# A change to a kernel

A Trainium2 kernel in raw Bass. Each change is traced through the code before it is run; then its result is given, and at the end why.

## The inputs

From the reference program:

~~~python
kernel_name = 'mk_macaron_d1_jaxref_r4_18c11b'
_drawn_inputs = setup_inputs
def setup_inputs(seed: int=0):
    np.random.seed(seed)
    _w = jnp.asarray
    def _L0_attn_setup():
        import jax, jax.numpy as jnp
        import numpy as np
        import math
        E, N, K, R = (256, 16, 4, 64)
        B, L = (2, 512)
        key = jax.random.key(seed)
        ks = jax.random.split(key, 8)
        gn = lambda k, sh, sc: jax.random.normal(k, sh, dtype=jnp.float32) * sc
        W_z = gn(ks[0], (E, E), E ** (-0.5))
        W_params = gn(ks[1], (R + 2 * N, E), E ** (-0.5))
        conv_w = gn(ks[2], (E, 1, K), 0.5)
        dt_std = R ** (-0.5) * 0.1
        W_dt = jax.random.uniform(ks[3], (E, R), jnp.float32, -dt_std, dt_std)
        b_dt = jnp.full((E,), math.log(math.expm1(0.001)), dtype=jnp.float32)
        A_log = jnp.tile(jnp.log(jnp.arange(1, N + 1, dtype=jnp.float32))[None, :], (E, 1))
        D = jnp.ones((E,), dtype=jnp.float32)
        W_out = gn(ks[4], (E, E), E ** (-0.5))
        x = jax.random.normal(ks[5], (B, L, E), dtype=jnp.float32)
        return dict(x=x, W_z=W_z, W_params=W_params, conv_w=conv_w, W_dt=W_dt, b_dt=b_dt, A_log=A_log, D=D, W_out=W_out)
    _L0_attn_in = _L0_attn_setup()
    def _L0_ffn_setup():
        import jax, jax.numpy as jnp
        import numpy as np
        DIM = 256
        HIDDEN = 768
        SCALE = 1.0 / 127.0
        def _dequant(w_int, dtype):
            return w_int.astype(dtype) * jnp.asarray(SCALE, dtype)
        key = jax.random.key(seed)
        k_x, k_g, k_u, k_d = jax.random.split(key, 4)
        x = jax.random.normal(k_x, (4, 512, DIM), dtype=jnp.float32)
        w_gate = jax.random.randint(k_g, (HIDDEN, DIM), -127, 128, dtype=jnp.int32)
        w_up = jax.random.randint(k_u, (HIDDEN, DIM), -127, 128, dtype=jnp.int32)
        w_down = jax.random.randint(k_d, (DIM, HIDDEN), -127, 128, dtype=jnp.int32)
        return {'x': x, 'w_gate': w_gate, 'w_up': w_up, 'w_down': w_down}
    _L0_ffn_in = _L0_ffn_setup()
    _d = {'L0_attn_x': _L0_attn_in['x'], 'L0_attn_W_z': _L0_attn_in['W_z'], 'L0_attn_W_params': _L0_attn_in['W_params'], 'L0_attn_conv_w': _L0_attn_in['conv_w'], 'L0_attn_W_dt': _L0_attn_in['W_dt'], 'L0_attn_b_dt': _L0_attn_in['b_dt'], 'L0_attn_A_log': _L0_attn_in['A_log'], 'L0_attn_D': _L0_attn_in['D'], 'L0_attn_W_out': _L0_attn_in['W_out'], 'L0_ffn_w_gate': _L0_ffn_in['w_gate'], 'L0_ffn_w_up': _L0_ffn_in['w_up'], 'L0_ffn_w_down': _L0_ffn_in['w_down']}
    _x0 = _d['L0_attn_x']
    _d['L0_attn_x'] = jax.random.normal(jax.random.fold_in(jax.random.key(seed), 1), (16, 1024, 256), dtype=_x0.dtype)
    del _x0
    return _d
def setup_inputs(seed=0):
    import zlib
    import numpy as np
    out = dict(_drawn_inputs(seed))
    spreads = {'L0_attn_b_dt': (-6.907255172729492, 0.6), 'L0_attn_D': (1.0, 0.6)}
    factors = {'L0_attn_W_z': 8.0,
     'L0_attn_W_params': 8.0,
     'L0_attn_conv_w': 8.0,
     'L0_attn_W_dt': 8.0,
     'L0_attn_A_log': 8.0,
     'L0_attn_W_out': 8.0}
    for name, (base, spread) in spreads.items():
        noise = np.random.default_rng([zlib.crc32(name.encode()), seed]).standard_normal(out[name].shape)
        drawn = base * np.exp(spread * noise) if base else spread * noise
        out[name] = jnp.asarray(drawn.astype(out[name].dtype))
    for name, factor in factors.items():
        out[name] = (out[name] * factor).astype(out[name].dtype)
    return out
~~~

## The kernel

This version passes the check below. Parts that the changes do not touch are left out, as marked.

~~~python
from contextlib import ExitStack
import numpy as np
import concourse.bass as bass
from concourse import mybir
ALU = mybir.AluOpType
ACT = mybir.ActivationFunctionType
AX_X = mybir.AxisListType.X
F32 = mybir.dt.float32
F32R = mybir.dt.float32r
F16 = mybir.dt.float16
I32 = mybir.dt.int32
P = 128
B, L, E = 16, 1024, 256
HID = 768
N, KW, R = 16, 4, 64
EH = E // P
CH = 512
NC = L // CH
TJ = CH // P
HM = HID // P
AHEAD, DECAYS = 2, 4
HIDS = 3
TANHS = 4
BANKS = 6
EPS = 1e-5
A_MIN = 1e-5
XS = 1024.0
Q = 127.0
GATE_HALF = 0.5 / (XS * Q)
H_SCALE = 0.25 / (XS * Q) ** 2
OUT_SCALE = 1.0 / Q
C_ROW, CD_ROW = 64, 96
PROWS = CD_ROW + N
LOOP_FROM, LOOP_TO = 2, 14
def steps(b):
    ssm, ffn1, ffn2, ln1 = 0 <= b < B, 0 <= b + 1 < B, 0 <= b - 1 < B, 1 <= b + 2 < B
    at = {q: [] for q in range(2 * N + 4)}
    def put(q, *ev):
        at[q].append(ev)
    def rows(q, lag, f, bt, c):
        put(q, "ln", f, bt, c)
        put(q, "lr", f, bt, c)
        put(q + lag, "lx", f, bt, c)
    def turned(q, f, bt, c):
        put(q, "T", f, bt, c)
        put(q, "Te", f, bt, c)
        if f != 2:
            put(q + 1, "Tl", f, bt, c)
    def hidden(f, bt, q0):
        for c in range(NC):
            for m in range(HM):
                q = q0 + c * (HM + 1) + m
                put(q, "gu", f, bt, c, m)
                put(q, "th", "gu", f, bt, c, m)
                put(q + 1, "sh", f, bt, c, m)
                put(q + 2, "hi", f, bt, c, m)
                put(q + 2, "lo", f, bt, c, m)
    def down(f, bt, c, q):
        for jp in range(2):
            put(q, "dn", f, bt, c, jp)
            put(q + 1, "rs", f, bt, c, jp)
    out = []
    if b == -1:
        for c in range(NC):
            out += [("ld", 0, c)] + [(k, 1, 0, c) for k in ("ln", "lr", "lx", "T", "Te", "Tl")]
    if ffn2:
        put(2, "gate", b - 1)
        for jp in range(2 * NC):
            put(3, "op", b - 1, jp)
            put(4, "ra", b - 1, jp)
        down(2, b - 1, 0, 22)
        down(2, b - 1, 1, 29)
        rows(6, 1, 3, b - 1, 0)
        turned(9, 3, b - 1, 0)
        rows(12, 1, 3, b - 1, 1)
        turned(15, 3, b - 1, 1)
    if ffn1:
        down(1, b + 1, 0, 8)
        down(1, b + 1, 1, 15)
        rows(10, 1, 2, b + 1, 0)
        turned(12, 2, b + 1, 0)
        rows(16, 1, 2, b + 1, 1)
        turned(18, 2, b + 1, 1)
        for c in range(NC):
            put(19, "pm", b + 1, c)
            put(20, "pe", b + 1, c)
        put(21, "pl", b + 1)
        for c in range(NC):
            for h in range(EH):
                put(20 + c, "cv", b + 1, h, c)
                put(20 + c, "th", "cv", b + 1, h, c)
                put(21 + c, "us", b + 1, h, c)
        put(23, "u0", b + 1)
        for h in range(EH):
            for kind, q in (("dt", 22), ("da", 22), ("dl", 23), ("dp", 24), ("df", 25)):
                for c in range(NC):
                    put(q + 2 * h, kind, b + 1, h, c)
        put(28, "dt0", b + 1)
        for h in range(EH):
            for c in range(NC):
                put(25 + h, "rm", b + 1, h, c)
                put(26 + h, "ai", b + 1, h, c)
    if ln1:
        for c in range(NC):
            put(17, "ld", b + 2, c)
        rows(21, 1, 1, b + 2, 0)
        turned(24, 1, b + 2, 0)
        rows(27, 1, 1, b + 2, 1)
        turned(30, 1, b + 2, 1)
    if ssm:
        for c in range(NC):
            for h in range(EH):
                put(4 + c, "z", b, h, c)
                put(4 + c, "th", "z", b, h, c)
                put(5 + c, "zs", b, h, c)
    if ffn1:
        hidden(1, b + 1, 0)
    if ffn2:
        hidden(2, b - 1, 14)
    for q in range(2 * N + 4):
        row, slot = (b, q + AHEAD) if q + AHEAD < 2 * N else (b + 1, q + AHEAD - 2 * N)
        if q < 2 * N and 0 <= row < B:
            out.append(("ex", row, slot // EH, slot % EH))
        if ssm and q < 2 * N:
            out.append(("scan", b, q // EH, q % EH))
        out += at[q]
        if ssm and q < 2 * N:
            if q:
                out.append(("cm", b, (q - 1) // EH, (q - 1) % EH))
            if q % EH == 0:
                out.append(("bc", b, q // EH))
        if ssm and q == 2 * N - 1:
            out.append(("cm", b, N - 1, EH - 1))
    if ffn1:
        for h in range(EH):
            out.append(("d", b + 1, h))
    if ffn2:
        for c in range(NC):
            out.append(("st", b - 1, c))
    return out
class Counts:
    def __init__(self):
        self.at, self.bank, self.prev, self.total, self.was = {}, {}, {}, {}, {}
        last = {}
        self.slope = {}
        count, jobs, order = {}, 0, {}
        for b in range(-1, B + 1):
            for ev in steps(b):
                kind = ev[0]
                if kind == "T" and ev[1] != 2:
                    self.was[ev] = last.get(("gu", ev[3]))
                elif kind == "hi":
                    self.was[ev] = last.get("dn")
                elif kind == "lx":
                    self.was[ev] = last.get("T")
                if kind in ("lx", "T"):
                    assert last.get("row", "T") != kind, "rows are normalised and transposed in turns"
                    last["row"] = kind
                if kind == "gu":
                    last["gu", ev[3]] = ev + ("up",)
                elif kind == "dn":
                    last["dn"] = ev
                elif kind == "T":
                    last["T"] = ev + (EH - 1,)
                for job in self.jobs(ev):
                    k = jobs % BANKS
                    self.bank[job] = k
                    self.at["ready", job] = self.at["free", job] = (k, jobs // BANKS + 1)
                    jobs += 1
                for sem, n in self.increments(ev):
                    for i in range(n):
                        count[sem] = count.get(sem, 0) + 1
                    self.at[sem, ev] = (sem, count[sem])
                    before = order.setdefault(sem, [])
                    self.prev[sem, ev] = list(before[-TANHS:])
                    before.append(ev)
            self.total[b] = dict(count, jobs=jobs)
        one, two = self.total[LOOP_FROM - 1], self.total[LOOP_FROM + 1]
        self.slope = {s: two[s] - one[s] for s in two if s != "jobs"}
        assert (two["jobs"] - one["jobs"]) % BANKS == 0
        self.bank_slope = (two["jobs"] - one["jobs"]) // BANKS
    @staticmethod
    def jobs(ev):
        kind = ev[0]
        if kind == "gu":
            return [ev + ("gate",), ev + ("up",)]
        if kind == "T":
            return [ev + (h,) for h in range(EH)]
        return [ev] if kind in ("dn", "op", "z", "pm", "cv", "dt", "rm") else []
    @staticmethod
    def increments(ev):
        kind = ev[0]
        if kind == "ln":
            return [("stats", 1), ("meanvar", 1)]
        if kind == "Te":
            return [("xhi", EH)] if ev[1] != 2 else []
        if kind == "cm":
            return [("weighted", 1), ("summed", 1)]
        one = {"bc": "c_spread", "gate": "gated", "pe": "c_high", "u0": "u_first", "dt0": "dt_first", "ai": "acc_begun",
               "d": "du", "da": "sp_exp", "dl": "sp_ln", "dp": "sp_sum", "df": "sp_added", "th": "tanh", "hi": "hi",
               "lo": "lo", "lr": "rstd", "lx": "normed", "ex": "decay", "scan": "scanned"}
        if kind in one:
            return [(one[kind], {"gate": EH, "da": 2, "dp": 3, "lr": 4}.get(kind, 1))]
        if kind in ("ld", "st"):
            return [(f"{kind}{ev[2]}", 16)]
        return []
def macaron_kernel(nc, x, W_z, W_params, conv_w, W_dt, b_dt, A_log, D, W_out, w_gate, w_up, w_down, out):
    K = Counts()
    with ExitStack() as ctx:
        def sb(name, shape, dt=F32):
            return ctx.enter_context(nc.sbuf_tensor(name, shape, dt))
        def sem(name):
            return ctx.enter_context(nc.semaphore(name))
        x_in = sb("x_in", [P, NC * TJ, E])
        x_mid = [sb(f"x_mid{i}", [P, NC * TJ, E]) for i in range(2)]
        x_fin = sb("x_fin", [P, NC * TJ, E])
        normed = sb("normed", [P, TJ, E])
        stats = sb("stats", [P, 2, TJ, 6])
# ... lines 219 to 225 left out
        hid = sb("hid", [P, HIDS, CH])
        hid_hi = sb("hid_hi", [P, HM, CH], F16)
        hid_lo = sb("hid_lo", [P, HM, CH], F16)
        zs = sb("zs", [P, EH, L])
        u = [sb(f"u{i}", [P, EH, 2 + L]) for i in range(2)]
        du = sb("du", [P, EH, L])
        dt = [sb(f"dt{i}", [P, EH, 1 + L]) for i in range(2)]
        params = sb("params", [P, L])
        c_parts = [sb(f"c_parts{i}", [P, L], F32R) for i in range(2)]
# ... lines 235 to 241 left out
        wu_t = sb("wu_t", [P, EH, HID], F16)
        wd_t = sb("wd_t", [P, HM, E], F16)
        wz_t = sb("wz_t", [P, EH, E])
        wp_t = sb("wp_t", [P, EH, PROWS])
# ... lines 246 to 262 left out
        flat = ring[:].rearrange("p s n -> p (s n)")
        st_g = flat[:, 0:HM * E]
        st_u = flat[:, HM * E:2 * HM * E]
        st_d = flat[:, 2 * HM * E:3 * HM * E]
        o = 3 * HM * E
        st_z, st_o = flat[:, o:o + EH * E], flat[:, o + EH * E:o + 2 * EH * E]
        o += 2 * EH * E
        st_p, st_dt = flat[:, o:o + E], flat[:, o + E:o + E + EH * R]
        work = [ctx.enter_context(nc.psum_tensor(f"work{i}", [P, CH], F32)) for i in range(BANKS)]
        c_bank = ctx.enter_context(nc.psum_tensor("c_bank", [P, L], F32))
        ready = [sem(f"bank_ready{i}") for i in range(BANKS)]
        free = [sem(f"bank_free{i}") for i in range(BANKS)]
        S = {s: sem(s) for s in K.slope}
        w_landed, w_set, w_turned, w_kept = sem("w_landed"), sem("w_set"), sem("w_turned"), sem("w_kept")
        s_ident, s_exp, s_set, s_flag, s_fix = sem("s_ident"), sem("s_exp"), sem("s_set"), sem("s_flag"), sem("s_fix")
        def wait(eng, what, step, turn, less=0, apart=False):
            if (what, step) not in K.at:
                return
            s, n = K.at[what, step]
            n -= less
            if what in ("ready", "free"):
                s, slope = (ready if what == "ready" else free)[s], K.bank_slope
            else:
                s, slope = S[s], K.slope[s]
            if turn is not None:
                n = eng.to_reg(turn * slope + n) if apart else turn * slope + n
                if apart:
                    eng.wait_ge(s_set, 1)
            eng.wait_ge(s, n)
        def wait_before(eng, what, step, back, turn):
            before = K.prev[what, step]
            if len(before) >= back:
                wait(eng, what, before[-back], turn)
        def bank(job):
            return work[K.bank[job]]
        def done(job):
            return ready[K.bank[job]]
        def freed(job):
            return free[K.bank[job]]
        def parts(eng, part):
            for b in range(-1, LOOP_FROM):
                part(b, None)
            with eng.Fori(0, (LOOP_TO - LOOP_FROM) // 2) as turn:
                for b in (LOOP_FROM, LOOP_FROM + 1):
                    part(b, turn)
            for b in range(LOOP_TO, B + 1):
                part(b, None)
        def row(b, turn):
            return b if turn is None else turn * 2 + b
        weight_loads = 13
        groups = 8 + 3 + 1 + 1 + 1 + 1 + 1
        block = ctx.enter_context(nc.Block())
        @block.sync
        def _(sp):
            for dst, src in (
                (st_g.bitcast(I32).rearrange("p (m e) -> p m e", m=HM), w_gate.rearrange("(m p) e -> p m e", p=P)),
                (st_u.bitcast(I32).rearrange("p (m e) -> p m e", m=HM), w_up.rearrange("(m p) e -> p m e", p=P)),
                (st_d.bitcast(I32).rearrange("p (h k) -> p h k", h=EH), w_down.rearrange("(h p) k -> p h k", p=P)),
                (st_z.rearrange("p (h e) -> p h e", h=EH), W_z.rearrange("(h p) e -> p h e", p=P)),
# ... lines 322 to 331 left out
            def part(b, turn):
                for ev in steps(b):
                    if ev[0] == "ld":
                        _, bt, c = ev
                        wait(sp, "free", ("dn", 1, bt - 1, c, 1), turn)
                        src = x[row(bt, turn)].rearrange("(c j p) e -> c p j e", c=NC, p=P)[c]
                        sp.dma_start(x_in[:, c * TJ:(c + 1) * TJ, :], src).then_inc(S[f"ld{c}"], 16)
                    elif ev[0] == "st":
                        _, bt, c = ev
                        wait(sp, "free", ("dn", 2, bt, c, 1), turn)
                        dst = out[row(bt, turn)].rearrange("(c j p) e -> c p j e", c=NC, p=P)[c]
                        sp.dma_start(dst, x_fin[:, c * TJ:(c + 1) * TJ, :]).then_inc(S[f"st{c}"], 16)
            parts(sp, part)
            for c in range(NC):
                sp.wait_ge(S[f"st{c}"], 16 * B)
        @block.tensor
        def _(pe):
# ... lines 349 to 351 left out
            def turn_group(blocks):
                nonlocal n
                if n >= BANKS:
                    pe.wait_ge(w_kept, n - BANKS + 1)
                for i, src in enumerate(blocks):
                    k, m = src.shape
                    last = pe.transpose(work[n % BANKS][0:m, i * P:i * P + k], src, ident[0:k, 0:k])
                last.then_inc(w_turned, 1)
                n += 1
            for w in (st_g, st_u):
                for k in range(EH):
                    for m0 in (0, 4):
                        turn_group([w[:, m * E + k * P:m * E + (k + 1) * P] for m in range(m0, min(m0 + 4, HM))])
            for m0 in range(0, HM, 2):
                turn_group([st_d[:, h * HID + m * P:h * HID + (m + 1) * P] for m in (m0, m0 + 1) for h in range(EH)])
            for w in (st_z, st_o):
# ... lines 368 to 376 left out
            def part(b, turn):
                def take(job):
                    s, n = K.at["free", job]
                    if n > 1:
                        n -= 1
                        pe.wait_ge(free[s], n if turn is None else turn * K.bank_slope + n)
                    return bank(job)
                for ev in steps(b):
                    kind = ev[0]
                    if kind == "T":
                        wait(pe, "normed", ("lx",) + ev[1:], turn)
                        for h in range(EH):
                            job = ev + (h,)
# ... lines 390 to 392 left out
                            last.then_inc(done(job), 1)
                    elif kind == "gu":
                        _, f, bt, c, m = ev
                        wait(pe, "free", ("T", 1 if f == 1 else 3, bt, c, EH - 1), turn)
                        for w, name in ((wg_t, "gate"), (wu_t, "up")):
                            job = ev + (name,)
                            dst = take(job)
                            for k in range(EH):
                                for i, part_ in enumerate((xt_hi[c], xt_lo[c])):
                                    last = pe.matmul(dst[:], w[:, k, m * P:(m + 1) * P], part_[:, k, :],
                                                     start=(k == 0 and i == 0), stop=(k == EH - 1 and i == 1))
                            last.then_inc(done(job), 1)
                    elif kind == "dn":
                        _, f, bt, c, jp = ev
                        wait(pe, "lo", ("lo", f, bt, c, HM - 1), turn)
                        dst = take(ev)
                        for j in range(2):
                            t = (2 * jp + j) * P
                            for m in range(HM):
                                for i, part_ in enumerate((hid_hi, hid_lo)):
                                    last = pe.matmul(dst[:, j * E:(j + 1) * E], part_[:, m, t:t + P], wd_t[:, m, :],
                                                     start=(m == 0 and i == 0), stop=(m == HM - 1 and i == 1))
                        last.then_inc(done(ev), 1)
                    elif kind == "op":
                        _, bt, jp = ev
                        wait(pe, "gated", ("gate", bt), turn)
                        dst = take(ev)
                        for j in range(2):
# ... lines 421 to 463 left out
                    elif kind == "bc":
                        _, bt, s = ev
                        wait(pe, "free", ("pm", bt, NC - 1), turn)
                        if s:
                            wait(pe, "weighted", ("cm", bt, s - 1, EH - 1), turn)
                        else:
                            wait(pe, "weighted", ("cm", bt - 1, N - 1, EH - 1), turn)
                        for c in range(NC):
                            last = pe.matmul(c_bank[:, c * CH:(c + 1) * CH], pick[C_ROW:P, s:s + 1].to_broadcast([P - C_ROW, P]),
# ... lines 473 to 476 left out
        def _(act):
# ... lines 478 to 481 left out
            def part(b, turn):
                for ev in steps(b):
                    kind = ev[0]
                    if kind == "lx":
# ... lines 486 to 488 left out
                        wait(act, "ready", K.was[ev], turn)
                        wait(act, "rstd", ("lr",) + ev[1:], turn)
                        for j in range(TJ):
                            last = nc.scalar.activation(normed[:, j, :], src[:, c * TJ + j, :], ACT.Identity,
                                                        bias=shift[:, slot, j:j + 1], scale=rstd[:, slot, j:j + 1])
                        last.then_inc(S["normed"], 1)
                    elif kind == "Te":
                        _, f, bt, c = ev
                        for h in range(EH):
                            job = ("T", f, bt, c, h)
                            wait(act, "ready", job, turn)
                            if f == 2:
                                if h == 0:
                                    wait(act, "ready", ("z", bt - 1, EH - 1, NC - 1), turn)
                                nc.scalar.activation(xt[:, h, KW - 1 + c * CH:KW - 1 + (c + 1) * CH], bank(job)[:],
                                                     ACT.Copy).then_inc(freed(job), 1)
# ... lines 505 to 508 left out
                    elif kind == "th":
# ... lines 510 to 512 left out
                        if len(before) == TANHS:
                            was = before[0][1:]
                            wait(act, "free", was + ("gate",) if was[0] == "gu" else was, turn)
                        slot = K.at["tanh", ev][1] % TANHS
                        nc.scalar.activation(tanh[:, slot, :], bank(job)[:], ACT.Tanh,
                                             scale=GATE_HALF if ev[1] == "gu" else 0.5).then_inc(S["tanh"], 1)
                    elif kind == "hi":
                        _, f, bt, c, m = ev
                        wait(act, "free", ("gu",) + ev[1:] + ("up",), turn)
                        if m == 0:
                            wait(act, "ready", K.was[ev], turn)
                        slot = K.at["hi", ev][1] % HIDS
                        nc.scalar.activation(hid_hi[:, m, :], hid[:, slot, :], ACT.Copy).then_inc(S["hi"], 1)
                    elif kind == "pe":
                        _, bt, c = ev
                        job = ("pm", bt, c)
                        wait(act, "ready", job, turn)
                        wait(act, "ready", ("rm", bt - 1, EH - 1, c), turn)
                        wait(act, "c_spread", ("bc", bt - 2, N - 1), turn)
                        src, t = bank(job), slice(c * CH, (c + 1) * CH)
                        nc.scalar.activation(params[0:R, t], src[0:R, :], ACT.Copy)
# ... lines 534 to 537 left out
                    elif kind == "da":
                        _, bt, h, c = ev
                        job = ("dt",) + ev[1:]
                        wait(act, "ready", job, turn)
                        wait(act, "scanned", ("scan", bt - 2, N - 1, EH - 1), turn)
                        y = dt[bt % 2][:, h, 1 + c * CH:1 + (c + 1) * CH]
                        nc.scalar.activation(y, bank(job)[:], ACT.Abs).then_inc(S["sp_exp"], 1)
                        wait(act, "sp_added", ("df", bt, h - 1, c) if h else ("df", bt - 1, EH - 1, c), turn)
                        nc.scalar.activation(sp_r[:, c, :], bank(job)[:], ACT.Relu).then_inc(freed(job), 1)
                        wait(act, "sp_exp", ev, turn, less=1)
                        nc.scalar.activation(y, y, ACT.Exp, scale=-1.0).then_inc(S["sp_exp"], 1)
                    elif kind == "dl":
                        _, bt, h, c = ev
                        wait(act, "sp_exp", ("da", bt, h, c), turn)
                        wait(act, "sp_sum", ("dp", bt, h - 1, c) if h else ("dp", bt - 1, EH - 1, c), turn)
                        nc.scalar.activation(sp_l[:, c, :], dt[bt % 2][:, h, 1 + c * CH:1 + (c + 1) * CH], ACT.Ln,
                                             bias=1.0).then_inc(S["sp_ln"], 1)
                    elif kind == "ex":
                        _, bt, s, h = ev
                        if s == 0 and h == 0:
                            wait(act, "dt_first", ("dt0", bt), turn)
                        before = K.prev["decay", ev]
                        if len(before) >= DECAYS:
                            wait(act, "scanned", ("scan",) + before[-DECAYS][1:], turn)
                        slot = K.at["decay", ev][1] % DECAYS
                        nc.scalar.activation(decay[:, slot, :], dt[bt % 2][:, h, 0:L], ACT.Exp,
# ... lines 564 to 566 left out
        def _(pool):
# ... lines 568 to 573 left out
            def part(b, turn):
                for ev in steps(b):
                    kind = ev[0]
                    if kind == "lr":
# ... lines 578 to 581 left out
                        if len(before) >= 2:
                            wait(pool, "normed", ("lx",) + before[-2][1:], turn)
                        wait(pool, "meanvar", ("ln",) + ev[1:], turn)
                        nc.gpsimd.tensor_tensor(r, meanvar[:, slot, :, 1], eps[:], ALU.add).then_inc(S["rstd"], 1)
                        wait(pool, "rstd", ev, turn, less=3)
                        nc.gpsimd.tensor_tensor(r, r, minus_half[:], ALU.pow).then_inc(S["rstd"], 1)
                        wait(pool, "rstd", ev, turn, less=2)
                        nc.gpsimd.tensor_tensor(shift[:, slot, :], meanvar[:, slot, :, 0], r, ALU.mult).then_inc(S["rstd"], 1)
                        wait(pool, "rstd", ev, turn, less=1, apart=True)
                        nc.gpsimd.tensor_scalar(shift[:, slot, :], shift[:, slot, :], -1.0, None, ALU.mult).then_inc(S["rstd"], 1)
                    elif kind == "lo":
                        m = ev[4]
                        wait(pool, "hi", ("hi",) + ev[1:], turn)
                        slot = K.at["lo", ev][1] % HIDS
                        nc.gpsimd.tensor_tensor(hid_lo[:, m, :], hid[:, slot, :], hid_hi[:, m, :],
                                                ALU.subtract).then_inc(S["lo"], 1)
                    elif kind == "dp":
                        _, bt, h, c = ev
                        y = dt[bt % 2][:, h, 1 + c * CH:1 + (c + 1) * CH]
                        wait_before(pool, "sp_sum", ev, 1, turn)
                        wait(pool, "sp_ln", ("dl", bt, h, c), turn, apart=True)
                        nc.gpsimd.tensor_scalar(sp_v[:], y, 1.0, 1.0, ALU.add, ALU.subtract).then_inc(S["sp_sum"], 1)
                        wait(pool, "sp_sum", ev, turn, less=2)
# ... lines 605 to 607 left out
                    elif kind == "cm":
                        _, bt, s, h = ev
                        if s == 0 and h == 0:
                            wait(pool, "acc_begun", ("ai", bt, EH - 1, NC - 1), turn)
                        wait(pool, "weighted", ev, turn)
                        wait_before(pool, "summed", ev, 2, turn)
# ... lines 614 to 616 left out
                    elif kind == "d":
                        _, bt, h = ev
                        if h == 0:
                            wait(pool, "u_first", ("u0", bt), turn)
                        wait(pool, "scanned", ("scan", bt - 1, N - 1, h), turn)
                        nc.gpsimd.tensor_tensor(du[:, h, :], u[bt % 2][:, h, 1:1 + L], u[bt % 2][:, h, 0:L],
                                                ALU.subtract).then_inc(S["du"], 1)
            parts(pool, part)
        @block.vector
        def _(dve):
            own = 0
            def then(ins):
                nonlocal own
                own += 1
                ins.then_inc(w_set, 1)
                dve.wait_ge(w_set, own)
# ... lines 633 to 660 left out
            def keep(copies):
                nonlocal n
                dve.wait_ge(w_turned, n + 1)
                for dst, src in copies(work[n % BANKS]):
                    last = nc.vector.tensor_copy(dst, src)
                last.then_inc(w_kept, 1)
                n += 1
# ... lines 668 to 686 left out
            def program(with_tiny):
                def part(b, turn):
                    for ev in steps(b):
                        kind = ev[0]
                        if kind == "ln":
# ... lines 692 to 694 left out
                            if f == 1:
                                wait(dve, f"ld{c}", ("ld", bt, c), turn)
                            elif f == 2:
                                wait(dve, "free", ("dn", 1, bt, c, 1), turn)
                            else:
                                wait(dve, "free", ("op", bt, 2 * c + 1), turn)
                            before = K.prev["meanvar", ev]
                            if len(before) >= 2:
                                wait(dve, "normed", ("lx",) + before[-2][1:], turn)
                            for j in range(TJ):
                                last = nc.vector.bn_stats(stats[:, slot, j, :], src[:, c * TJ + j, :])
# ... lines 706 to 710 left out
                        elif kind == "Tl":
                            _, f, bt, c = ev
                            for h in range(EH):
                                job = ("T",) + ev[1:] + (h,)
                                if h == 0:
                                    wait(dve, "xhi", ("Te",) + ev[1:], turn)
                                nc.vector.scalar_tensor_tensor(xt_lo[c][:, h, :], bank(job)[:], XS, xt_hi[c][:, h, :],
                                                               ALU.mult, ALU.subtract).then_inc(freed(job), 1)
                        elif kind == "sh":
                            gu = ("gu",) + ev[1:]
                            wait(dve, "tanh", ("th",) + gu, turn)
                            i = K.at["lo", ("lo",) + ev[1:]][1] % HIDS
                            wait_before(dve, "lo", ("lo",) + ev[1:], HIDS, turn)
                            nc.vector.scalar_tensor_tensor(hid[:, i, :], tanh[:, K.at["tanh", ("th",) + gu][1] % TANHS, :], 1.0,
                                                           bank(gu + ("gate",))[:], ALU.add,
                                                           ALU.mult).then_inc(freed(gu + ("gate",)), 1)
                            wait(dve, "free", gu + ("gate",), turn)
                            wait(dve, "ready", gu + ("up",), turn)
                            nc.vector.scalar_tensor_tensor(hid[:, i, :], hid[:, i, :], H_SCALE, bank(gu + ("up",))[:],
                                                           ALU.mult, ALU.mult).then_inc(freed(gu + ("up",)), 1)
                        elif kind == "rs":
                            _, f, bt, c, jp = ev
# ... lines 733 to 739 left out
                        elif kind == "ra":
                            _, bt, jp = ev
                            job = ("op", bt, jp)
                            t = slice(2 * jp, 2 * jp + 2)
                            wait(dve, f"st{jp // 2}", ("st", bt - 1, jp // 2), turn)
                            wait(dve, "ready", job, turn)
                            nc.vector.tensor_tensor(
                                x_fin[:, t, :].rearrange("p j e -> p (j e)"), bank(job)[:],
                                x_mid[bt % 2][:, t, :].rearrange("p j e -> p (j e)"), ALU.add).then_inc(freed(job), 1)
                        elif kind == "gate":
                            _, bt = ev
                            wait(dve, "summed", ("cm", bt, N - 1, EH - 1), turn)
                            for h in range(EH):
                                nc.vector.scalar_tensor_tensor(acc[bt % 2][:, h, :], acc[bt % 2][:, h, :], 0.25, zs[:, h, :],
                                                               ALU.mult, ALU.mult).then_inc(S["gated"], 1)
                        elif kind == "zs":
                            _, bt, h, c = ev
                            job = ("z",) + ev[1:]
                            wait(dve, "tanh", ("th",) + job, turn)
                            wait(dve, "gated", ("gate", bt - 1), turn)
                            nc.vector.scalar_tensor_tensor(zs[:, h, c * CH:(c + 1) * CH], tanh[:, K.at["tanh", ("th",) + job][1] % TANHS, :], 1.0,
                                                           bank(job)[:], ALU.add, ALU.mult).then_inc(freed(job), 1)
# ... lines 762 to 769 left out
                        elif kind == "us":
                            _, bt, h, c = ev
                            job = ("cv",) + ev[1:]
                            wait(dve, "tanh", ("th",) + job, turn)
                            wait(dve, "du", ("d", bt - 2, EH - 1), turn)
                            nc.vector.scalar_tensor_tensor(u[bt % 2][:, h, 2 + c * CH:2 + (c + 1) * CH],
                                                           tanh[:, K.at["tanh", ("th",) + job][1] % TANHS, :], 1.0, bank(job)[:],
                                                           ALU.add, ALU.mult).then_inc(freed(job), 1)
                        elif kind == "u0":
                            _, bt = ev
                            wait(dve, "free", ("cv", bt, EH - 1, 0), turn)
                            nc.vector.tensor_copy(u[bt % 2][:, :, 1:2], u[bt % 2][:, :, 2:3]).then_inc(S["u_first"], 1)
                        elif kind == "df":
                            _, bt, h, c = ev
                            y = dt[bt % 2][:, h, 1 + c * CH:1 + (c + 1) * CH]
                            wait(dve, "free", ("dt",) + ev[1:], turn)
                            wait(dve, "sp_sum", ("dp",) + ev[1:], turn)
                            nc.vector.tensor_tensor(y, sp_r[:, c, :], y, ALU.add).then_inc(S["sp_added"], 1)
                        elif kind == "dt0":
                            _, bt = ev
                            for h in range(EH):
                                wait(dve, "sp_added", ("df", bt, h, 0), turn)
                            nc.vector.tensor_copy(dt[bt % 2][:, :, 0:1], dt[bt % 2][:, :, 1:2]).then_inc(S["dt_first"], 1)
                        elif kind == "ai":
                            _, bt, h, c = ev
                            job = ("rm",) + ev[1:]
                            t = acc[bt % 2][:, h, c * CH:(c + 1) * CH]
                            wait(dve, "ready", job, turn)
                            wait(dve, "u_first", ("u0", bt), turn)
                            nc.vector.tensor_tensor(t, bank(job)[:], u[bt % 2][:, h, 1 + c * CH:1 + (c + 1) * CH],
                                                    ALU.mult).then_inc(freed(job), 1)
# ... lines 801 to 803 left out
                        elif kind == "scan":
                            _, bt, s, h = ev
                            i, a = K.at["scanned", ev][1] % 2, K.at["decay", ("ex",) + ev[1:]][1] % DECAYS
                            if s == 0:
                                wait(dve, "du", ("d", bt, h), turn)
                            wait(dve, "decay", ("ex",) + ev[1:], turn)
                            was = K.prev["scanned", ev][-2:]
                            if len(was) == 2:
                                wait(dve, "weighted", ("cm",) + was[0][1:], turn)
                            scan = nc.vector.tensor_tensor_scan(g[:, i, :], du[:, h, :], decay[:, a, :], 0.0, ALU.add, ALU.mult)
                            if not with_tiny:
                                scan.then_inc(S["scanned"], 1)
                                continue
                            _, k = K.at["scanned", ev]
                            at = 4 * (k - 1) if turn is None else turn * (4 * K.slope["scanned"]) + 4 * (k - 1)
                            scan.then_inc(s_fix, 1)
                            if len(was) == 2:
                                wait(dve, "summed", ("cm",) + was[0][1:], turn)
                            v = cg[:, i, :]
                            nc.vector.scalar_tensor_tensor(v, dt[bt % 2][:, h, 0:L], tiny[:, h, s:s + 1], u[bt % 2][:, h, 1:1 + L],
                                                           ALU.mult, ALU.mult).then_inc(s_fix, 1)
                            dve.wait_ge(s_fix, at + 2)
                            nc.vector.tensor_tensor_scan(v, decay[:, a, :], v, 0.0, ALU.mult, ALU.add).then_inc(s_fix, 1)
                            dve.wait_ge(s_fix, at + 3)
                            nc.vector.tensor_scalar(g[:, i, :], g[:, i, :], kept[:, h, s:s + 1], None, ALU.mult).then_inc(s_fix, 1)
                            dve.wait_ge(s_fix, at + 4)
                            nc.vector.tensor_tensor(g[:, i, :], g[:, i, :], v, ALU.add).then_inc(S["scanned"], 1)
                        elif kind == "cm":
                            _, bt, s, h = ev
                            i = K.at["weighted", ev][1] % 2
                            wait(dve, "scanned", ("scan",) + ev[1:], turn)
                            wait(dve, "c_spread", ("bc", bt, s), turn)
                            was = K.prev["weighted", ev][-2:]
                            if len(was) == 2:
# ... lines 838 to 845 left out
INS = ("L0_attn_x", "L0_attn_W_z", "L0_attn_W_params", "L0_attn_conv_w", "L0_attn_W_dt", "L0_attn_b_dt", "L0_attn_A_log",
       "L0_attn_D", "L0_attn_W_out", "L0_ffn_w_gate", "L0_ffn_w_up", "L0_ffn_w_down")
def kernel(**inputs):
    import concourse.bacc as bacc
    from concourse.bass_utils import run_bass_kernel_spmd
    nc = bacc.Bacc("TRN2", target_bir_lowering=False, num_devices=1, dynamic_dma_scratch_size=1024)
    arrays, args = {}, []
    for name in INS:
        a = np.ascontiguousarray(inputs[name])
        arrays[name] = a
        args.append(nc.dram_tensor(name, a.shape, mybir.dt.from_np(a.dtype), kind="ExternalInput").ap())
    out = nc.dram_tensor("out", (B, L, E), F32, kind="ExternalOutput").ap()
    macaron_kernel(nc, *args, out)
    return run_bass_kernel_spmd(nc, [arrays], core_ids=[0]).results[0]["out"]
~~~

## The check

Each version is built for the chip and then run in the instruction-level simulator with its race detector on. The run must end, and the outputs must be finite and agree with the reference within bounds. A version can fail by a data race, a semaphore race, a deadlock, NaN or inf, wrong values, a read of memory that it has not written, or a refusal by the build. The simulator fills memory that was never written with NaN and refuses most reads of bytes that still belong to an earlier tile.

## Change 1, to the kernel above

~~~diff
--- before.py
+++ after.py
@@ -32,112 +32,96 @@
 C_ROW, CD_ROW = 64, 96
 PROWS = CD_ROW + N
 LOOP_FROM, LOOP_TO = 2, 14
+AT = {
+    "gate": [2], "op": [3, 3.1, 3.2, 3.3], "ra": [4, 4.1, 4.2, 4.3],
+    "dn1": [8, 8.1, 15, 15.1], "rs1": [9, 9.1, 16, 16.1], "dn2": [22, 22.1, 29, 29.1], "rs2": [23, 23.1, 30, 30.1],
+    "ln3": [6, 12], "lr3": [6, 12], "lx3": [7, 13], "T3": [9, 15], "Te3": [9, 15], "Tl3": [10, 16],
+    "ln2": [10, 16.2], "lr2": [10, 16.2], "lx2": [11, 17], "T2": [12, 18], "Te2": [12, 18],
+    "ln1": [21, 27], "lr1": [21, 27], "lx1": [22, 28], "T1": [24, 30], "Te1": [24, 30], "Tl1": [25, 31],
+    "pm": [19, 19], "pe": [20, 20], "pl": [21],
+    "cv": [20, 21, 20, 21], "thcv": [20, 21, 20, 21], "us": [21, 22, 21, 22], "u0": [23],
+    "dt": [22, 22, 25.2, 25.2], "da": [22, 22, 25.2, 25.2], "dl": [23, 23, 26.2, 26.2], "dp": [24, 24, 27.2, 27.2],
+    "df": [25, 25, 28.2, 28.2], "dt0": [28.5], "rm": [25, 25, 26, 26], "ai": [26, 26, 27, 27],
+    "z": [4, 5, 4, 5], "thz": [4, 5, 4, 5], "zs": [5, 6, 5, 6],
+    "gu1": [0, 7], "gu2": [14, 21], "st": [35, 35], "ld": [17, 17], "d": [34, 34],
+    "bc": [.9] * 16, "cm": [1.9], "ex": [-.1],
+}
+PACE = {"gu1": 1, "gu2": 1}
+LAGS = {"th": .1, "sh": 1, "hi": 2, "lo": 2.1}
 def steps(b):
     ssm, ffn1, ffn2, ln1 = 0 <= b < B, 0 <= b + 1 < B, 0 <= b - 1 < B, 1 <= b + 2 < B
-    at = {q: [] for q in range(2 * N + 4)}
-    def put(q, *ev):
-        at[q].append(ev)
-    def rows(q, lag, f, bt, c):
-        put(q, "ln", f, bt, c)
-        put(q, "lr", f, bt, c)
-        put(q + lag, "lx", f, bt, c)
-    def turned(q, f, bt, c):
-        put(q, "T", f, bt, c)
-        put(q, "Te", f, bt, c)
-        if f != 2:
-            put(q + 1, "Tl", f, bt, c)
-    def hidden(f, bt, q0):
+    out = []
+    def put(name, i, *ev):
+        out.append((AT[name][i], len(out), ev))
+    def rows(f, bt):
+        for c in range(NC):
+            for kind in ("ln", "lr", "lx", "T", "Te") + (("Tl",) if f != 2 else ()):
+                put(f"{kind}{f}", c, kind, f, bt, c)
+    def hidden(f, bt):
         for c in range(NC):
             for m in range(HM):
-                q = q0 + c * (HM + 1) + m
-                put(q, "gu", f, bt, c, m)
-                put(q, "th", "gu", f, bt, c, m)
-                put(q + 1, "sh", f, bt, c, m)
-                put(q + 2, "hi", f, bt, c, m)
-                put(q + 2, "lo", f, bt, c, m)
-    def down(f, bt, c, q):
-        for jp in range(2):
-            put(q, "dn", f, bt, c, jp)
-            put(q + 1, "rs", f, bt, c, jp)
-    out = []
+                q = AT[f"gu{f}"][c] + m * PACE[f"gu{f}"]
+                for lag, ev in ((0, ("gu",)), (LAGS["th"], ("th", "gu")), (LAGS["sh"], ("sh",)), (LAGS["hi"], ("hi",)),
+                                (LAGS["lo"], ("lo",))):
+                    out.append((q + lag, len(out), ev + (f, bt, c, m)))
+    def down(f, bt):
+        for c in range(NC):
+            for jp in range(2):
+                put(f"dn{f}", 2 * c + jp, "dn", f, bt, c, jp)
+                put(f"rs{f}", 2 * c + jp, "rs", f, bt, c, jp)
+    if ssm:
+        for q in range(2 * N):
+            out.append((q, -1, ("scan", b, q // EH, q % EH)))
+            out.append((q + AT["cm"][0], len(out), ("cm", b, q // EH, q % EH)))
+        for s in range(N):
+            out.append((EH * s + AT["bc"][s], len(out), ("bc", b, s)))
+        for h in range(EH):
+            for c in range(NC):
+                put("z", EH * h + c, "z", b, h, c)
+                put("thz", EH * h + c, "th", "z", b, h, c)
+                put("zs", EH * h + c, "zs", b, h, c)
+    for q in range(2 * N):
+        row, slot = (b, q + AHEAD) if q + AHEAD < 2 * N else (b + 1, q + AHEAD - 2 * N)
+        if 0 <= row < B:
+            out.append((q + AT["ex"][0], len(out), ("ex", row, slot // EH, slot % EH)))
+    if ffn2:
+        put("gate", 0, "gate", b - 1)
+        for jp in range(2 * NC):
+            put("op", jp, "op", b - 1, jp)
+            put("ra", jp, "ra", b - 1, jp)
+        rows(3, b - 1)
+        hidden(2, b - 1)
+        down(2, b - 1)
+        for c in range(NC):
+            put("st", c, "st", b - 1, c)
+    if ffn1:
+        hidden(1, b + 1)
+        down(1, b + 1)
+        rows(2, b + 1)
+        for c in range(NC):
+            put("pm", c, "pm", b + 1, c)
+            put("pe", c, "pe", b + 1, c)
+        put("pl", 0, "pl", b + 1)
+        for h in range(EH):
+            for c in range(NC):
+                i = EH * h + c
+                put("cv", i, "cv", b + 1, h, c)
+                put("thcv", i, "th", "cv", b + 1, h, c)
+                put("us", i, "us", b + 1, h, c)
+                for kind in ("dt", "da", "dl", "dp", "df", "rm", "ai"):
+                    put(kind, i, kind, b + 1, h, c)
+            put("d", h, "d", b + 1, h)
+        put("u0", 0, "u0", b + 1)
+        put("dt0", 0, "dt0", b + 1)
+    if ln1:
+        for c in range(NC):
+            put("ld", c, "ld", b + 2, c)
+        rows(1, b + 2)
+    first = []
     if b == -1:
         for c in range(NC):
-            out += [("ld", 0, c)] + [(k, 1, 0, c) for k in ("ln", "lr", "lx", "T", "Te", "Tl")]
-    if ffn2:
-        put(2, "gate", b - 1)
-        for jp in range(2 * NC):
-            put(3, "op", b - 1, jp)
-            put(4, "ra", b - 1, jp)
-        down(2, b - 1, 0, 22)
-        down(2, b - 1, 1, 29)
-        rows(6, 1, 3, b - 1, 0)
-        turned(9, 3, b - 1, 0)
-        rows(12, 1, 3, b - 1, 1)
-        turned(15, 3, b - 1, 1)
-    if ffn1:
-        down(1, b + 1, 0, 8)
-        down(1, b + 1, 1, 15)
-        rows(10, 1, 2, b + 1, 0)
-        turned(12, 2, b + 1, 0)
-        rows(16, 1, 2, b + 1, 1)
-        turned(18, 2, b + 1, 1)
-        for c in range(NC):
-            put(19, "pm", b + 1, c)
-            put(20, "pe", b + 1, c)
-        put(21, "pl", b + 1)
-        for c in range(NC):
-            for h in range(EH):
-                put(20 + c, "cv", b + 1, h, c)
-                put(20 + c, "th", "cv", b + 1, h, c)
-                put(21 + c, "us", b + 1, h, c)
-        put(23, "u0", b + 1)
-        for h in range(EH):
-            for kind, q in (("dt", 22), ("da", 22), ("dl", 23), ("dp", 24), ("df", 25)):
-                for c in range(NC):
-                    put(q + 2 * h, kind, b + 1, h, c)
-        put(28, "dt0", b + 1)
-        for h in range(EH):
-            for c in range(NC):
-                put(25 + h, "rm", b + 1, h, c)
-                put(26 + h, "ai", b + 1, h, c)
-    if ln1:
-        for c in range(NC):
-            put(17, "ld", b + 2, c)
-        rows(21, 1, 1, b + 2, 0)
-        turned(24, 1, b + 2, 0)
-        rows(27, 1, 1, b + 2, 1)
-        turned(30, 1, b + 2, 1)
-    if ssm:
-        for c in range(NC):
-            for h in range(EH):
-                put(4 + c, "z", b, h, c)
-                put(4 + c, "th", "z", b, h, c)
-                put(5 + c, "zs", b, h, c)
-    if ffn1:
-        hidden(1, b + 1, 0)
-    if ffn2:
-        hidden(2, b - 1, 14)
-    for q in range(2 * N + 4):
-        row, slot = (b, q + AHEAD) if q + AHEAD < 2 * N else (b + 1, q + AHEAD - 2 * N)
-        if q < 2 * N and 0 <= row < B:
-            out.append(("ex", row, slot // EH, slot % EH))
-        if ssm and q < 2 * N:
-            out.append(("scan", b, q // EH, q % EH))
-        out += at[q]
-        if ssm and q < 2 * N:
-            if q:
-                out.append(("cm", b, (q - 1) // EH, (q - 1) % EH))
-            if q % EH == 0:
-                out.append(("bc", b, q // EH))
-        if ssm and q == 2 * N - 1:
-            out.append(("cm", b, N - 1, EH - 1))
-    if ffn1:
-        for h in range(EH):
-            out.append(("d", b + 1, h))
-    if ffn2:
-        for c in range(NC):
-            out.append(("st", b - 1, c))
-    return out
+            first += [("ld", 0, c)] + [(k, 1, 0, c) for k in ("ln", "lr", "lx", "T", "Te", "Tl")]
+    return first + [ev for _, _, ev in sorted(out)]
 class Counts:
     def __init__(self):
         self.at, self.bank, self.prev, self.total, self.was = {}, {}, {}, {}, {}
~~~

### Trace

1. The diff, hunk by hunk.
 - New tables `AT`, `PACE`, `LAGS`: positions for each event, some fractional.
 - `steps(b)`: events are now tuples (position, insertion index, event), sorted at the end. Scans carry index -1. No buffer, shape, semaphore or engine instruction is edited. The order feeds every queue and `Counts` (banks, semaphore values, `was`, `prev`).

2. Does the sort compare safely? Keys are (float, int, tuple). Index `len(out)` is unique for non-scans. Scans share -1 but have distinct integer positions q. No tie reaches the event tuple. The queues all walk the same total order, so a deadlock requires a wait on an event later in that order, or a slot wait whose freeing comes later.

3. List lengths. "bc" has 16 entries, N = 16. "cv", "dt", "rm", "z" have 4, index `EH * h + c` with EH = 2 up to 3. "op" 4 = 2·NC. "dn1" index `2 * c + jp` up to 3. "gu1" 2. "d" indexed by h, 2; "u0", "dt0", "pl", "gate" 1. All fit.

4. Scan and ex. Old order at q: ex, scan, at[q], cm of q-1, bc. New: ex at q-0.1, scan at q, bc(s) at 2s+0.9, cm(q) at q+1.9. For q=2: ex 1.9, cm(0) at 1.9. Scan(b,0,0) at 0, bc(b,0) at 0.9, cm(0) at 1.9, scan 2 at 2. Scan q waits for "weighted" of cm(q-2) (`was[0]`), at q-0.1: earlier. Scan q waits ex q, whose position is q-2-0.1, earlier. Ex slot: target index q+2 waits for scan(target-4) = scan q-2, earlier. First ex of row b+1: slots 30, 31 of row b, at 29.9 and 30.9; waits `("dt0", b+1)` at 28.5. Earlier.

5. Does cm cross bc? bc(s) at 2s+0.9 waits "weighted" `("cm", bt, s - 1, EH - 1)`, which is q = 2s-1, position 2s+0.9. A tie: index decides. The cm events are appended in the q loop before all bc events, so cm(2s-1) sorts before bc(s). DVE cm waits bc(s) for q=2s (2s+1.9) later. For s=0 the wait is cm(bt-1, 15, 1), position 32.9 of the previous segment, earlier. So the tie closes the right way.

6. Does any increment order matter for wait values? DVE and Pool emit cm in the same order; "weighted" and "summed" both count per event. DVE cm q waits scan q: earlier. The bank c_bank is read by cm, written by bc only after weighted of the last cm; closes.

7. Segment end. cm(31) is at 32.9, `d` at 34, `st` at 35. gate(b-1) is at 2 in the next segment, waits cm(b-1,15,1): earlier. `d(b+1)` waits scan(b,15,h) and u0; scan(b+1,0) waits d(b+1): earlier. Scans of the next segment start after d at 34. Good.

8. FFN1 for b+1. gu1 c=0: positions 0..5, c=1: 7..12. gu waits "free" of T1 (b+1, c), placed in segment b-1 at 24 and 30: earlier. T1 for c=0 of b+2 at 24 overwrites xt_hi[0]: `was` for T with f != 2 is last gu at the same chunk, `last.get(("gu", ev[3]))`. The key ev[3] for T = ("T", f, bt, c) is c; for gu, ev[3] is c. Last gu for c=0 before 24: gu2 at 14..19. After T3 at 9 (c=0) gu1 c=0 ends at 5. T3 c=1 at 15: gu1 c=1 ended at 12; gu2 c=1 starts 21. T1 c=1 at 30: gu2 c=1 ends at 26. Good, all chunk users precede.

9. Tl: Tl3 c=0 at 10, c=1 at 16; gu2 at 14 and 21 after. Tl1 at 25, 31. T2 banks freed by Te2. "xt" readers conv and z are next.

10. xt handling. T2/Te2 write xt at 12, 18. Te2 h == 0 waits ready of `("z", bt - 1, EH - 1, NC - 1)`; bt = b+1, z(b,1,1) position 5: earlier. Order of z: previously c outer, h inner; now z positions [4,5,4,5] for index 2h+c: h0c0 at 4, h0c1 at 5, h1c0 at 4, h1c1 at 5. The last is still (1,1), being inserted last at 5. The conv at 20 reads xt including previous columns; c=1 chunk needs T2 c=1 at 18. Earlier.

11. Normalisation alternation: the assert "rows are normalised and transposed in turns". lx/T positions: lx3 7, T3 9, lx2 11, T2 12, lx3 13, T3 15, lx2 17, T2 18, lx1 22, T1 24, lx1 28, T1 30. Alternate. `lx` waits `was` T ready. The lr/ln slots: order ln3 6, ln2 10, ln3 12, ln2 16.2, ln1 21, 27. ln waits normed of the one two back: ln at 12 waits lx3(0) at 7; ln 16.2 waits lx2(0) at 11; ln 21 waits lx3(1) at 13. All earlier, and lx order equals ln order.

12. ln2 c=1 at 16.2 waits `("dn", 1, bt, c, 1)` free, freed by rs1 index 3 at 16.1. Earlier by position. ln2 c=0 at 10 waits rs1 index 1 at 9.1. ln3 c=0 at 6 waits op(1) freed by ra at 4.1; c=1 op(3) ra 4.3. Good.

13. Down. dn1 c=0 at 8, 8.1 waits lo(…,5). With gu at 5, lo is at 5+2.1 = 7.1: earlier. dn1 c=1 at 15: last gu 12, lo 14.1. hid_hi overwriting: hi c=1 m=0 at 7+2 = 9, waits ready of last dn: dn1(0,1) at 8.1. Is that also last before hi2 c=0 m=0 at 16? Last dn is 15.1. hi2 c=1 m=0 at 23, last dn 22.1; lo2 c=0 m=5 at 19+2.1=21.1 before 22. Next segment hi1 m=0 at 2, last dn 29.1; lo2 c=1 m=5 at 26+2.1 = 28.1 before 29. Good. `lo` m=0 writes hid_lo after waiting for hi, which waits dn ready; closes.

14. sh order: sh at q+1, th at q+.1. hi waits free of gu up, from sh, at q+2. hid slots: sh of m waits lo of m-3 via `wait_before(..., HIDS)`; lo at m-3+2.1 = m-0.9, sh at m+1. hid index sequence is by lo order; equals sh order with constant lag. Does the hi order equal lo order? Both constant lags, and gu1/gu2 never overlap (12 then 14), so slots by K.at["hi"] and K.at["lo"] agree.

15. Bank order and tanh slots. PE `take(job)` waits for the release of the job six earlier. Also slot count `n>1`. Check dense places. Near q=4: gu1 m=4 at 4 (2 jobs), z h0c0, z h1c0. Jobs in order: gu3 at 3 (2), op0..op3 at 3,3.1,3.2,3.3. Position 3: insertion order has op before gu1: op0(3), gu3 gate, gu3 up (3), op1, op2, op3. Then at 4: z0, z(1,0) inserted first, then ra0 (4), gu4. z00 waits six back: op0, freed by ra0 at 4, which is inserted after z. Is it a deadlock? The PE waits for DVE ra0. DVE's order before ra0: cm etc., scan(4); sh(gu3) at 4 is inserted later than ra. DVE needs nothing from z00 before ra0. zs is at 5. So a release later in the order is not by itself a cycle; dependencies must be followed.

16. Follow that: z00 needs ra0 (DVE). z10 needs gu3 gate, freed by sh3 at 4. DVE items up to sh3: ra0 at 4, sh3 at 4, then ra1 4.1. Sh3 needs th3 on ACT at 3.1; ACT before it: nothing at 4. So sh3 completes, z10 goes. gu4 gate needs gu3 up (sh3), gu4 up needs op1, ra1 at 4.1. DVE between: sh3's lo wait is earlier Pool. ra1 needs op1 ready, done. Fine. ACT order: thz(0,0), thz(1,0) at 4, then hi/th4 4.1; none blocks DVE ra.

17. At 5: z01, z11 (previous six: z00,z10,gu4g,gu4u preceded by op2,op3). z01 needs op2: ra 4.2. z11 needs op3: 4.3. gu5 gate needs z00, zs at 5; gu5 up needs z10, zs at 5. DVE zs(0,0) needs thz at 4; thz waits its tanh slot: fourth previous tanh released. DVE at 5 order: scan, zs00, zs10, sh4. zs00 needs th; th order: gu3(3.1), z00, z10, gu4(4.1), z01, z11, gu5(5.1). z01's slot four back is gu3, freed. z11's is z00, zs at 5 in DVE; ACT waits; zs00 depends on th z00 and on gate(b-1) at 2, earlier. Fine. gu5's is z10. Good.

18. At 19-22. Jobs: 18: T2 c1 (2), gu2 m4 (2); insertion has hidden(2) first: gu4g,u, T0,T1. 19: gu5g,u, pm0, pm1. pm0 waits T0? Six back from pm0: gu4g,u,T0,T1,gu5g,u → gu4g, sh at 19. pm1: gu4u, same. 20: cv(0,0), cv(1,0): T0,T1 freed Te2 18. 21: gu2c1 m0 (2): gu5g,u, sh at 20; cv01, cv11: pm0, pm1, freed by pl at 21. 22: order dn2 first? hidden(2) gu m1 (2) precedes down: needs cv00, cv10, freed by us at 21. dt00,dt01: gu m0, sh 22; dn2 22.1: dn2(0) at 22 sits between gu and dt: order gu1g,gu1u,dn0,dt00,dt01,dn1(22.1).

19. Six back: dn0 needs gu0g, dt00 needs gu0u (sh 22), dt01 needs cv01, dn1 needs cv11. us(0,1),(1,1) at 22. DVE at 22: sh0 inserted first; it needs th(gu c1 m0) at 21.1. ACT th slot four back: cv(0,0)... at 21 th: cv01, cv11, gu0 ; preceded by cv00, cv10 at 20, gu5 19.1. gu0's four back is cv00, freed by us 21. Fine. ACT at 22: lx1 inserted last; da00, da01 before. da00 waits dt00 ready, which needs sh0: DVE needs th at 21.1, earlier. da01 needs dt01, needs us01: th cv01 at 21, done. lx1 then; T1 at 24. da waits df of h-1 or the previous row. Good.

20. 23-26.2: jobs 23: gu2 (2): dn? six back: gu1g,gu1u, sh 23. 24: gu3 (2): dn0 (rs 23), dt00 (da). T1: dt01, dn1 (rs 23.1). Insertion: gu then T. 25: gu4: gu2g,u sh 24; rm00, rm01 : gu3g,u sh 25. 25.2: dt10,dt11: T's, freed by Tl1 at 25. 26: gu5: gu4's? six back: gu4g,gu4u (sh 26, needs th 25.1). rm10, rm11: rm00, rm01, ai at 26. Order at 26: gu5g,gu5u,rm10,rm11. PE gu5g waits sh4 at DVE 26. DVE before sh4 at 26: scan; sh inserted first. ACT th4 at 25.1 before da at 25.2. Good; sh3 at 25 likewise th 24.1. Tl1 needs Te1 24.

21. da(1,c) at 25.2 waits `("df", bt, 0, c)` at 25: earlier. dl(1,c) 26.2 waits dp(0) 24. dp(1) 27.2 ; sp_v is serialised on Pool. df(1) at 28.2, before dt0 28.5. But dt0 waits only `df(bt,h,0)`; DVE order df(1,0) 28.2. ex at 29.9 reads all of dt through L. ex waits only dt0: does it cover df(h,c=1)? Both df(1,0) and df(1,1) at 28.2 are issued ahead of dt0 on DVE; VectorE queue is strict FIFO and dt0's increment follows them. Old code had the same relation, df before dt0. This is not weakened.

22. Shared-semaphore order. In the segments, each semaphore is one engine's, in its order, except `free[k]`, incremented by ACT or DVE in turn. Free values are consumed by the next take in sequence, and `wait("free", T…)` targets an exact count; a later job in that bank cannot be freed before PE took it, after the earlier one was freed. "rstd", "sp_exp", "sp_sum" belong to one engine. `sp_exp` less=1 means da increments adjacent. Fine.

23. Cross-order data hazards now altered: u, params, c_parts. pe at 20 (row b+1) waits rm(bt-1) and bc(bt-2,15). `pl` at 21 after pe: left out (part). The params are read by dt at 22 and 25.2, rm at 25, 26. rm of (b) was before. us writes u[bt%2] with "du" of bt-2. But ai(bt-2) and tiny's scan read u: both are on DVE as us, and gate(bt-2), ahead of us(bt), waits for "summed" of cm(bt-2,15,1), which follows both. With u0 at 23: waits `("cv", bt, EH-1, 0)` free, i.e. us(1,0). Cv order now: c outer still (20: 00,10; 21: 01,11), since index 2h+c. u0 covers c 0 of h0 earlier. For u, d at 34 waits only u0: reads all of u; us(…,1) at 22 precede u0 on DVE. ai waits u0. Good.

24. zs overwrite waits gate(b-1) at 2; z at 4: earlier. acc: ai(b+1) at 26 writes acc[(b+1)%2], last read by op(b-1) at 3..3.3; its guard is by row parity, left out (part) or by ra's ordering on DVE after op ready (4.3). DVE program order ra(op ready) before ai closes it.

25. x buffers: ld(b+2,c) at 17 waits `("dn", 1, bt-1, c, 1)` free: rs1(b+1) at 9.1, 16.1. Earlier. lx1 reads x_in at 22; ln1 at 21. x_in readers rs1 done. x_mid[bt%2]: rs1(b+1) writes x_mid[(b+1)%2] at 9.1; ra(b-1) reads the same parity x_mid[(b-1)%2] at 4..4.3 and frees the op banks, which PE takes again before dn1 at 8, and rs1 waits for dn1 ready. x_fin: ra(b-1) waits st(b-2). ACT lx3 c=1 at 13 reads x_fin; rs2 c=1 at 30 writes it, ordered through T3/gu2/dn2.

26. Loop periodicity: counts at b=1 and b=3 differ by steady-state; `bank_slope` assert asks jobs per two segments divisible by 6. Per segment: gu 48, T 12, dn 8, op 4, z 4, pm 2, cv 4, dt 4, rm 4 = 90; 180/6 = 30. Slots: tanh per segment 24+8 = 32; mod 4 zero. hi 24, mod 3 zero. decay 32. As before. Segments 2..13 are full; `K.prev`/`was` across boundary from segment 1: full as well (b-1=0). b=1 waits fine, and all totals match.

27. Segment b=-1: `first` has ld/ln…; then hidden(1,0), etc. ex for row 0: row = b+1 = 0, slots q=30,31. ld(1) at 17. rows(1,1). `ex` only if row in range. At b=15: ffn1 absent. At b=16: row=16 excluded, gate(15), hidden(2). Assert alternation at b=16: lx3,T3,lx3,T3 fine. b=-1: first lx T lx T, then lx2 11... ends fine.
 In b=-1 gu1 six-back chain: normal.

28. Remaining dense spots: position 8–16. 8: gu1 c1 m1 inserted before dn1(0) (8), dn 8.1; 9: hidden(1)/T3: T3 two, gu m2 two; T3 c0 needs gu m0's? six back of T0: gu1g,gu1u,dn0,dn1 preceded by gu0g,gu0u: sh 8. gu m2: gu1g,u sh 9. 12: T3 none; gu5, T2. 15: T3 c1 (2), gu2 m1 (2), dn1 15, 15.1. T0 six back among gu2 m0 (14), preceded by T2/gu5 at 12, long freed. 27-31: dn2 at 29, T1 at 30 need rm, dn freed 30: T1 two follow rm10,rm11,dn,dn; fine.

29. Forecast. The schedule reproduces the old one with small shifts. Every printed wait is on an earlier event or on a release that breaks no cycle. The riskiest access is bc against cm at the tied 2s+0.9, closed by insertion order and `wait(pe, "weighted", ("cm", bt, s - 1, EH - 1), turn)`. Left-out lines (the rest of op, the pl and rm guards) leave a small residue. A pass is expected.

Verdict before the run: it passes the check (chance of passing: 84 in 100).

### Result

The version passed the check.

## Why change 1 passed

A near version deadlocked:

~~~text
DeadlockException: Deadlock detected!
simulate(): machine quiescent with 21 timeline(s) still parked — deadlock:
  core 0 I-14547: parked on SemWait { wait: SyncWait { sync_type: semaphore, id: 109, ant_name: Some("bank_free3"), wait_mode: sem_ge_imm, wait_value: Some(6), wait_reg: None }, receive_overhead_ns: 11 }
  core 0 I-4682: parked on SemWait { wait: SyncWait { sync_type: semaphore, id: 115, ant_name: Some("rstd"), wait_mode: sem_ge_imm, wait_value: Some(16), wait_reg: None }, receive_overhead_ns: 8 }
[cut]
~~~

From that version to this one:

~~~diff
--- before.py
+++ after.py
@@ -37,10 +37,10 @@
     "dn1": [8, 8.1, 15, 15.1], "rs1": [9, 9.1, 16, 16.1], "dn2": [22, 22.1, 29, 29.1], "rs2": [23, 23.1, 30, 30.1],
     "ln3": [6, 12], "lr3": [6, 12], "lx3": [7, 13], "T3": [9, 15], "Te3": [9, 15], "Tl3": [10, 16],
-    "ln2": [10, 16], "lr2": [10, 16], "lx2": [11, 17], "T2": [12, 18], "Te2": [12, 18],
+    "ln2": [10, 16.2], "lr2": [10, 16.2], "lx2": [11, 17], "T2": [12, 18], "Te2": [12, 18],
     "ln1": [21, 27], "lr1": [21, 27], "lx1": [22, 28], "T1": [24, 30], "Te1": [24, 30], "Tl1": [25, 31],
     "pm": [19, 19], "pe": [20, 20], "pl": [21],
     "cv": [20, 21, 20, 21], "thcv": [20, 21, 20, 21], "us": [21, 22, 21, 22], "u0": [23],
-    "dt": [22, 22, 24, 24], "da": [22, 22, 24, 24], "dl": [23, 23, 25, 25], "dp": [24, 24, 26, 26], "df": [25, 25, 27, 27],
-    "dt0": [28], "rm": [25, 25, 26, 26], "ai": [26, 26, 27, 27],
+    "dt": [22, 22, 25.2, 25.2], "da": [22, 22, 25.2, 25.2], "dl": [23, 23, 26.2, 26.2], "dp": [24, 24, 27.2, 27.2],
+    "df": [25, 25, 28.2, 28.2], "dt0": [28.5], "rm": [25, 25, 26, 26], "ai": [26, 26, 27, 27],
     "z": [4, 5, 4, 5], "thz": [4, 5, 4, 5], "zs": [5, 6, 5, 6],
     "gu1": [0, 7], "gu2": [14, 21], "st": [35, 35], "ld": [17, 17], "d": [34, 34],
~~~

The easiest place to break is a DVE wait on a release that DVE itself makes. `ln2` for c=1 runs `wait(dve, "free", ("dn", 1, bt, c, 1), turn)`, and that bank is freed by the second `rs1` of the chunk, at 16.1. This version places `ln2` at 16.2, after it.

The near version had `"ln2": [10, 16]`, so DVE waited for its own later instruction. The counts match in segment b=-1: `("dn", 1, 0, 1, 1)` is job 33, counting from 0, so bank 3, count 6. That is `bank_free3` at 6. Its `lr` is the fourth, so `rstd` reaches 16, and the second parked wait is likely ACT's `lx` behind it. The message does not name engines or the pair. The rule comes from the code: an in-order queue must not wait on its own later release.

The dt row hid a second cycle (not run). With `da` for h=1 at 24, it waited for `df` of h=0 at 25. On DVE that sat behind `sh` at 25, which needed the `th` at 24.1, behind `da` on ACT. At 25.2 `da` follows the `th` at 25.1, and DVE reaches `df` first.

On a chip. No chip run of this version is shown, and a pass in the simulator leaves that open.

The trace in hindsight. The forecast was right. Step 12 decided it: "rs1 index 3 at 16.1. Earlier by position", before `ln2` at 16.2. Steps 20 and 21 close the second cycle: the `th` at 25.1 precedes `da` at 25.2, and `df` of h=0 stands at 25.

Step 28 is false: "T1 at 30 need rm". Six jobs back from those two T jobs are the gate and up jobs of the gu at 26, freed by `sh` at 27.

Step 29 ranked bc against cm as riskiest; the near run points to `ln2` against `rs1`. Step 5 assumed that the two float sums tie exactly, without showing it.

The pass settles the doubts about order and the left-out lines of `op` and guards of `pl` and `rm` (steps 23, 24, 29) for the simulator only.

To carry over. When a change reorders events shared by several in-order queues, check each wait whose release is made on the same queue, down to fractional positions, and follow cross-engine waits through the instructions queued ahead of each release.
